# A change to a kernel

A Trainium2 kernel in raw Bass. Each change is traced through the code before it is run; then its result is given, and at the end why.

## The inputs

From the reference program:

~~~python
kernel_name = 'mk_sandwich_d2_jaxref_r8_96af5b'
~~~

The reference program's inputs, by name, type and shape:

~~~text
L0_attn_hidden_states: float32 [2, 512, 512]
L0_attn_in_proj_w: float32 [10304, 512]
L0_attn_conv_weight: float32 [6144, 4]
L0_attn_conv_bias: float32 [6144]
L0_attn_dt_bias: float32 [64]
L0_attn_A_log: float32 [64]
L0_attn_D: float32 [64]
L0_attn_norm_weight: float32 [4096]
L0_attn_out_proj_w: float32 [512, 4096]
L0_ffn_gate_t: int32 [1792, 512]
L0_ffn_up_t: int32 [1792, 512]
L0_ffn_down_t: int32 [512, 1792]
L0_ffn_gate_s: float32 [1792]
L0_ffn_up_s: float32 [1792]
L0_ffn_down_s: float32 [512]
L1_attn_Wq: float32 [512, 512]
L1_attn_bq: float32 [512]
L1_attn_Wk: float32 [512, 512]
L1_attn_bk: float32 [512]
L1_attn_Wv: float32 [512, 512]
L1_attn_bv: float32 [512]
L1_attn_Wo: float32 [512, 512]
L1_attn_bo: float32 [512]
L1_ffn_gate_w: float32 [512, 8]
L1_ffn_expert_w: float32 [8, 512, 512]
~~~

## The kernel

This version passes the check below. Parts that the changes do not touch are left out, as marked.

~~~python
import numpy as np
import concourse.bass as bass
from concourse import mybir
from concourse.alu_op_type import AluOpType as ALU
from contextlib import ExitStack
F32 = mybir.dt.float32
F32R = mybir.dt.float32r
BF16 = mybir.dt.bfloat16
I32 = mybir.dt.int32
U32 = mybir.dt.uint32
ACT = mybir.ActivationFunctionType
AX = mybir.AxisListType.X
P = 128
DM = 512
KT = DM // P
NB, L = 2, 512
NT = NB * L // P
CH = L // P
EPS = 1e-5
H, HP, NS, G, KC = 64, 64, 128, 8, 4
HG = H // G
GI = HG * HP
CT = GI // P + 2
JB, JC = CT - 2, CT - 1
FF = 1792
FT = FF // P
FP = FT // 2
AH, HD = 32, 16
AT = DM // P
HT = P // HD
NE = 8
STAGES = 4
class Count:
    def __init__(self, sem):
        self.sem, self.n = sem, 0
    def inc(self, instruction):
        self.n += 1
        instruction.then_inc(self.sem, 1)
        return self.n
def program(nc, hidden, w_conv, w_gate, w_dt, conv_w, conv_b, dt_bias, A_log, Dskip, norm_w, w_out,
            ff_gu, ff_dn, gate_s, up_s, down_s, wq, wk, bqk, wv, bv, wo, bo, gate_w, expert_w, out):
    ctx = ExitStack()
    with ctx:
        def sb(name, shape, dt=F32, stack=ctx):
            return stack.enter_context(nc.sbuf_tensor(name, shape, dt))
        def sem(name):
            return ctx.enter_context(nc.semaphore(name))
        banks = ctx.enter_context(nc.psum_tensor("banks", [P, 8, 512], F32))
        def bk(i):
            return banks[:, i, :]
        x = sb("x", [P, NT, DM])
        acc = sb("acc", [P, NT, DM])
        xTh = sb("xTh", [P, KT, NB * L], F32R)
        xTl = sb("xTl", [P, KT, NB * L], F32R)
# ... lines 55 to 57 left out
        after = sb("after", [P, P], F32R)
        mhalf = sb("mhalf", [P, NT])
        epsc = sb("epsc", [P, 1])
        stats = sb("stats", [P, NT, 6])
        mv = sb("mv", [P, NT, 2])
        ve = sb("ve", [P, NT])
        rs = sb("rs", [P, NT])
        A = ExitStack()
        def sa(name, shape, dt=F32):
            return sb(name, shape, dt, A)
# ... lines 68 to 104 left out
        B = ExitStack()
        def sf(name, shape, dt=F32):
            return sb(name, shape, dt, B)
# ... lines 108 to 114 left out
        dsb = sf("dsb", [P, DM])
# ... lines 116 to 121 left out
        C = ExitStack()
        def sc(name, shape, dt=F32):
            return sb(name, shape, dt, C)
# ... lines 125 to 155 left out
        D = ExitStack()
        def sd(name, shape, dt=F32):
            return sb(name, shape, dt, D)
# ... lines 159 to 171 left out
        we = sd("we", [P, NT, NE])
        D.close()
        x_in = sem("x_in")
        small_in = sem("small_in")
        wc_in, wg_in, wo_in, x_again = (sem(s) for s in ("wc_in", "wg_in", "wo_in", "x_again"))
        wc_hi, wc_lo, wg_hi, wg_lo, wo_hi, wo_lo, wo_scaled, wdt_hi, wdt_lo = (sem(s) for s in (
            "wc_hi", "wc_lo", "wg_hi", "wg_lo", "wo_hi", "wo_lo", "wo_scaled", "wdt_hi", "wdt_lo"))
        ynT_lo, wc_lo2 = sem("ynT_lo"), sem("wc_lo2")
        consts = sem("consts")
        nsem = {w: sem(f"norm_{w}") for w in ("dve", "var", "rstd", "xn", "tr", "hi", "lo")}
        dt_ps, dt_dve, dt_act, dt_cum = sem("dt_ps"), sem("dt_dve"), sem("dt_act"), sem("dt_cum")
        par_ready, cur_ready = sem("par_ready"), sem("cur_ready")
        acc_clear = sem("acc_clear")
# ... lines 185 to 188 left out
        m_ready, yo_ready, yo_used, yi_ready, y_part, y_ready = (sem(s) for s in ("m_ready", "yo_ready", "yo_used", "yi_ready", "y_part", "y_ready"))
        st_ready, state_ready, ss_ready, ssv_ready, rg_ready = (sem(s) for s in ("st_ready", "state_ready", "ss_ready", "ssv_ready", "rg_ready"))
        gate_ready, tg_ready, gate_used, yn_ready, yn_tr, o_ready, out_added = (sem(s) for s in ("gate_ready", "tg_ready", "gate_used", "yn_ready", "yn_tr", "o_ready", "out_added"))
        gu_in, dn_in, gu_cast, dn_cast, f_small, f_dve, f_clear, fsc_ready = (sem(s) for s in ("gu_in", "dn_in", "gu_cast", "dn_cast", "f_small", "f_dve", "f_clear", "fsc_ready"))
        hid_f, hid_hi = sem("hid_f"), sem("hid_hi")
        gate_ps, up_ps, f_tanh, f_part, hid_ready, down_ps, down_added = (sem(s) for s in ("gate_ps", "up_ps", "f_tanh", "f_part", "hid_ready", "down_ps", "down_added"))
        a_small, aq_in, awr_in, v_ps, v_f, v_hi, v_ready, sel_ready = (sem(s) for s in (
# ... lines 196 to 202 left out
        at_ps, at_hi, at_lo, ao_ps, ao_ready = (sem(s) for s in ("at_ps", "at_hi", "at_lo", "ao_ps", "ao_ready"))
        r_in, lg_ps, r_dve, r_act, r_iota, d_clear, ex_ps, ex_added = (sem(s) for s in ("r_in", "lg_ps", "r_dve", "r_act", "r_iota", "d_clear", "ex_ps", "ex_added"))
        ew_in = [sem("ew_in0"), sem("ew_in1")]
        e_hi, e_lo, rw_hi, rw_lo = (sem(s) for s in ("e_hi", "e_lo", "rw_hi", "rw_lo"))
        stored = sem("stored")
        block = ctx.enter_context(nc.Block())
        def block_done(eng, q):
            if q == 1:
                eng.wait_ge(out_added, G * NT)
            elif q == 2:
                eng.wait_ge(f_dve, 1 + NT)
            elif q == 3:
                eng.wait_ge(ao_ready, NT)
            elif q == 4:
                eng.wait_ge(ex_added, NT + NE * NT)
        def norm_wait(eng, q, what, n):
            eng.wait_ge(nsem[what], (max(2 * q - 1, 0) if what in ("var", "rstd") else NT * q) + n)
        norm_steps = Count(nsem["dve"])
        def conv_stage(group):
            t = xbc[:, :, :].rearrange("p a b -> p (a b)") if group == 0 else x[:, :, :].rearrange("p a b -> p (a b)")
            return t[:, 0:KT * CT * P].rearrange("p (k c) -> p k c", k=KT)
        gate_stage, out_stage = x[:, 0:KT, :], x[:, KT:2 * KT, :]
        def pair(ap):
            return ap.rearrange("p (h c) -> p h c", h=HG)
        def products(o, terms, first=True, last=True):
            terms = [t for ah, al, bh, bl in terms for t in ((ah, bh), (ah, bl), (al, bh))]
            for n, (a, b) in enumerate(terms):
                m = nc.tensor.matmul(o, a, b, start=first and n == 0, stop=last and n == len(terms) - 1)
            return m
        def low(eng, o, full, high):
            return eng.tensor_tensor(o, full, high.bitcast(F32), ALU.subtract)
        def hid_part(t, q):
            return t[:, q % 2, q // 2 * L:(q // 2 + 1) * L]
        def conv_tiles(s, last):
            if s in (0, 1, 2):
                return (CT + 2 * s, CT + 2 * s + 1)
            if s in (4, 5, 6) and not last:
                return (NB * CT + 2 * (s - 4), NB * CT + 2 * (s - 4) + 1)
            return ()
        CONV_BANKS = (0, 2)
        def conv_made(g, s, last):
            return NB * CT * g + CT + sum(len(conv_tiles(r, last)) for r in range(s))
        def entered(g, i):
            return (CH - 1) * NB * g + (CH - 1) * (i // CH)
        UNITS = 16 * NB
        PREP = {s + 1: s for s in range(10)}
        def stacked(b, n):
            return (qs, ks)[n // 4][:, b, n % 4, :]
        def passes_ahead(t, s, last):
            piece = PREP.get(s % 16) if s < UNITS else None
            if piece is None or (last and s >= 16):
                return None
            return ((t, 1) if s < 16 else (t + 1, 0)) + (piece,)
        def group_steps(eng, step):
            for s in range(NT):
                step(0, s, True, False)
            with eng.Fori(1, G - 1) as g:
                for s in range(NT):
                    step(g, s, False, False)
            for s in range(NT + 2):
                step(G - 1, s, False, True)
        def heads(row):
            return cur[:, row, :].unsqueeze(2).to_broadcast([P, HG, HP])
        @block.sync
        def _(sp):
# ... lines 268 to 280 left out
            with sp.Fori(0, G - 1) as g:
                sp.wait_ge(wg_lo, KT * g + KT)
                sp.wait_ge(wo_lo, KT * g + KT)
                sp.dma_start(conv_stage(1), w_conv[bass.ds(g + 1, 1)]).then_inc(wc_in, 16)
                sp.wait_ge(wc_lo, 2 * g + KT + 2)
                sp.wait_ge(wc_lo2, 2 * g + KT + 2)
                sp.dma_start(gate_stage, w_gate[bass.ds(g + 1, 1)]).then_inc(wg_in, 16)
                sp.dma_start(out_stage, w_out[bass.ds(g + 1, 1)]).then_inc(wo_in, 16)
            sp.wait_ge(wg_lo, KT * G)
            sp.wait_ge(wo_lo, KT * G)
            for i in range(NT):
                sp.dma_start(x[:, i, :], hidden[i * P:(i + 1) * P, :]).then_inc(x_again, 16)
            if STAGES >= 2:
                sp.wait_ge(h_ready, NB * CT * G)
                sp.dma_start(gur[:, :, :, :, :], ff_gu[0]).then_inc(gu_in, 16)
                sp.dma_start(dnr[:, :, :], ff_dn[0]).then_inc(dn_in, 16)
                block_done(sp, 1)
                sp.dma_start(gus[:, 0, :], gate_s).then_inc(f_small, 16)
                sp.dma_start(gus[:, 1, :], up_s).then_inc(f_small, 16)
                sp.dma_start(dsb[:, :], down_s.partition_broadcast(P)).then_inc(f_small, 16)
                with sp.Fori(0, FP - 1) as f:
                    sp.wait_ge(gu_cast, KT * f + KT)
                    sp.dma_start(gur[:, :, :, :, :], ff_gu[bass.ds(f + 1, 1)]).then_inc(gu_in, 16)
                    sp.wait_ge(dn_cast, 2 * f + 2)
                    sp.dma_start(dnr[:, :, :], ff_dn[bass.ds(f + 1, 1)]).then_inc(dn_in, 16)
            if STAGES >= 3:
                sp.wait_ge(down_ps, NT * FP)
                sp.dma_start(awr, wv).then_inc(awr_in, 16)
                sp.dma_start(aqr[:, 0, :, :], wq[0]).then_inc(aq_in, 16)
# ... lines 310 to 315 left out
                with sp.Fori(0, AT - 1) as t:
                    sp.wait_ge(aq_lo, 2 * t + 2)
                    sp.dma_start(aqr[:, 0, :, :], wq[bass.ds(t + 1, 1)]).then_inc(aq_in, 16)
                    sp.dma_start(aqr[:, 1, :, :], wk[bass.ds(t + 1, 1)]).then_inc(aq_in, 16)
            if STAGES >= 4:
                sp.wait_ge(s_ready, 16 * NB * AT)
# ... lines 322 to 324 left out
                with sp.Fori(0, NE // 2 - 1) as e:
                    for s in range(2):
                        sp.wait_ge(e_lo, 2 * KT * e + KT * (s + 1))
                        sp.dma_start(ew[:, s, :, :], expert_w[bass.ds(2 * e + 2 + s, 1)]).then_inc(ew_in[s], 16)
            for i in range(NT):
                norm_wait(sp, STAGES, "xn", i + 1)
                sp.dma_start(out[i * P:(i + 1) * P, :], x[:, i, :]).then_inc(stored, 16)
            sp.wait_ge(stored, 16 * NT)
        def norm_vector(q):
            d = norm_steps
            def moments(src):
                for i in range(NT):
                    at = d.inc(nc.vector.bn_stats(stats[:, i, :], src[:, i, :]))
                nc.vector.wait_ge(d.sem, at)
                for i in range(NT):
                    at = d.inc(nc.vector.bn_aggr(mv[:, i, :], stats[:, i, :]))
                nc.vector.wait_ge(d.sem, at)
                nc.vector.tensor_scalar(ve[:, :], mv[:, :, 1], EPS, None, ALU.add).then_inc(nsem["var"], 1)
            if q > 0:
                block_done(nc.vector, q)
                moments(acc)
                if q == 1:
                    nc.vector.wait_ge(x_again, 16 * NT)
                norm_wait(nc.vector, q, "rstd", 1)
                for i in range(NT):
                    at = d.inc(nc.vector.tensor_scalar(acc[:, i, :], acc[:, i, :], mv[:, i, 0:1], rs[:, i:i + 1],
                                                       ALU.subtract, ALU.mult))
                    nc.vector.wait_ge(d.sem, at)
                    ins = nc.vector.tensor_tensor(x[:, i, :], x[:, i, :], acc[:, i, :], ALU.add)
                    if q == STAGES:
                        ins.then_inc(nsem["xn"], 1)
                    else:
                        at = d.inc(ins)
                nc.vector.wait_ge(d.sem, d.n)
            else:
                nc.vector.wait_ge(x_in, 16 * NT)
            if q < STAGES:
                moments(x)
                norm_wait(nc.vector, q, "rstd", 2 if q else 1)
                for i in range(NT + 1):
                    if i < NT:
                        nc.vector.tensor_scalar(acc[:, i, :], x[:, i, :], mv[:, i, 0:1], rs[:, i:i + 1],
                                                ALU.subtract, ALU.mult).then_inc(nsem["xn"], 1)
                    if i >= 1:
                        norm_wait(nc.vector, q, "hi", i)
                        low(nc.vector, xTl[:, :, (i - 1) * P:i * P], bk((i - 1) % 2).rearrange("p (k t) -> p k t", k=KT),
                            xTh[:, :, (i - 1) * P:i * P]).then_inc(nsem["lo"], 1)
        def norm_pool(q):
            for r in range((q > 0) + (q < STAGES)):
                norm_wait(nc.gpsimd, q, "var", r + 1)
                nc.gpsimd.tensor_tensor(rs[:, :], ve[:, :], mhalf[:, :], ALU.pow).then_inc(nsem["rstd"], 1)
        def norm_tensor(q):
            for i in range(NT):
                norm_wait(nc.tensor, q, "xn", i + 1)
                if i >= 2:
                    norm_wait(nc.tensor, q, "lo", i - 1)
                for k in range(KT):
                    mmi = nc.tensor.transpose(bk(i % 2)[:, k * P:(k + 1) * P], acc[:, i, k * P:(k + 1) * P], ident[:, :])
                mmi.then_inc(nsem["tr"], 1)
        def norm_scalar(q):
            for i in range(NT):
                norm_wait(nc.scalar, q, "tr", i + 1)
                nc.scalar.copy(xTh[:, :, i * P:(i + 1) * P],
                               bk(i % 2).rearrange("p (k t) -> p k t", k=KT)).then_inc(nsem["hi"], 1)
        @block.gpsimd
        def _(pool):
            pool.memset(ones[:, :], 1.0).then_inc(consts, 1)
            pool.memset(mhalf[:, :], -0.5).then_inc(consts, 1)
            pool.memset(epsc[:, :], EPS).then_inc(consts, 1)
            pool.wait_ge(consts, 3)
            pool.affine_select(out=ident[:, :], in_=ones[:, :], compare_op=ALU.is_equal, fill=0.0, base=0,
                               pattern=[[-1, P]], channel_multiplier=1).then_inc(consts, 1)
            pool.affine_select(out=upto[:, :], in_=ones[:, :], compare_op=ALU.is_ge, fill=0.0, base=0,
                               pattern=[[1, P]], channel_multiplier=-1).then_inc(consts, 1)
            pool.affine_select(out=after[:, :], in_=ones[:, :], compare_op=ALU.is_gt, fill=0.0, base=0,
                               pattern=[[-1, P]], channel_multiplier=1).then_inc(consts, 1)
            norm_pool(0)
            def decays(i):
                for part, a in enumerate((ah, al)):
                    m = pool.tensor_tensor(am[:, part, :, :], a[:, i, :].bitcast(F32).unsqueeze(2).to_broadcast([P, HG, P]),
                                           upto[:, :].unsqueeze(1).to_broadcast([P, HG, P]), ALU.mult)
                m.then_inc(am_ready, 1)
            pool.wait_ge(consts, 6)
            for k in range(KT):
                pool.wait_ge(wc_hi, k + 1)
                low(pool, wcl[:, k, :], conv_stage(0)[:, k, :], wch[:, k, :]).then_inc(wc_lo, 1)
            norm_wait(pool, 0, "tr", NT)
            pool.memset(acc[:, :, :], 0.0).then_inc(acc_clear, 1)
            def step(g, s, first, last):
                if s < NT and not (last and s == NT - 1):
# ... lines 415 to 441 left out
                if s < NT:
                    if not (first and s == 0):
                        pool.wait_ge(y_ready, NT * g + s)
                    pool.tensor_tensor(pair(xd[:, :]), src, heads(5 * NT), ALU.mult).then_inc(xd_ready, 1)
                if not (first and s == 0) and s <= NT:
                    n = NT * g + s
                    pool.wait_ge(ss_ready, n)
                    pool.tensor_tensor(ssv[:, i % 2:i % 2 + 1], ss[:, i % 2:i % 2 + 1], epsc[:, :],
                                       ALU.add).then_inc(ssv_ready, 1)
                    pool.wait_ge(ssv_ready, n)
                    pool.tensor_tensor(rg[:, i % 2:i % 2 + 1], ssv[:, i % 2:i % 2 + 1], mhalf[:, 0:1],
                                       ALU.pow).then_inc(rg_ready, 1)
                if s == 3 and not last:
                    for k in (2, 3):
                        pool.wait_ge(wc_hi, KT * g + KT + k + 1)
                        low(pool, wcl[:, k, :], conv_stage(1)[:, k, :], wch[:, k, :]).then_inc(wc_lo, 1)
                if s == NT - 1 and not last:
                    gate_low(g + 1)
            def gate_low(g):
                for k in range(KT):
                    pool.wait_ge(wg_hi, KT * g + k + 1)
                    low(pool, wgl[:, k, :], gate_stage[:, k, :], wgh[:, k, :]).then_inc(wg_lo, 1)
            pool.wait_ge(ah_ready, 1)
            decays(0)
            gate_low(0)
            group_steps(pool, step)
            norm_pool(1)
            if STAGES >= 2:
                norm_wait(pool, 1, "tr", NT)
                pool.memset(acc[:, :, :], 0.0).then_inc(f_clear, 1)
                norm_pool(2)
            if STAGES >= 3:
                pool.memset(futf[:, :], 0.0).then_inc(sel_ready, 1)
                pool.wait_ge(sel_ready, 1)
                pool.affine_select(out=futf[:, :], in_=futf[:, :], compare_op=ALU.is_ge, fill=-1e30, base=0,
                                   pattern=[[-1, P]], channel_multiplier=1).then_inc(sel_ready, 1)
                for k in range(KT):
                    pool.wait_ge(aw_hi, k + 1)
                    low(pool, awl[:, k, :], awr[:, k, :], awh[:, k, :]).then_inc(aw_lo, 1)
                for t in range(AT):
                    for w in range(2):
                        pool.wait_ge(aq_hi, 2 * t + w + 1)
                        low(pool, aql[:, w, :, :], aqr[:, w, :, :], aqh[:, w, :, :]).then_inc(aq_lo, 1)
                    if t == 0:
                        for k in range(KT):
                            pool.wait_ge(aw_hi, KT + k + 1)
                            low(pool, awl[:, k, :], awr[:, k, :], awh[:, k, :]).then_inc(aw_lo, 1)
                norm_pool(3)
            if STAGES >= 4:
                norm_wait(pool, 3, "tr", NT)
                pool.wait_ge(rw_hi, 1)
                low(pool, rwl[:, :, :], rw[:, :, :], rwh[:, :, :]).then_inc(rw_lo, 1)
                pool.iota(which[:, :], pattern=[[1, NE]], base=0, channel_multiplier=0,
                          allow_small_or_imprecise_dtypes=True).then_inc(r_iota, 1)
                pool.memset(acc[:, :, :], 0.0).then_inc(d_clear, 1)
                with pool.Fori(0, NE // 2) as e:
                    for s in range(2):
                        for k in range(KT):
                            pool.wait_ge(e_hi, 2 * KT * e + KT * s + k + 1)
                            low(pool, ewl[:, s, k, :], ew[:, s, k, :], ewh[:, s, k, :]).then_inc(e_lo, 1)
                norm_pool(4)
        @block.scalar
        def _(act):
            act.wait_ge(wc_in, 16)
# ... lines 506 to 519 left out
            def first_tap(n, q):
                act.wait_ge(h_ready, n + 1)
                if not (isinstance(n, int) and n < 2):
                    act.wait_ge(xbc_ready, n - 1)
                nc.scalar.activation(tap[:, q % 2, :], bk(CONV_BANKS[q % 2]), ACT.Identity,
                                     bias=parg[:, CT * KC + q:CT * KC + q + 1],
                                     scale=parg[:, KC * q + KC - 1:KC * q + KC]).then_inc(tap0, 1)
            def tanh(n, q):
                act.wait_ge(taps, 3 * n + 3)
                if not (isinstance(n, int) and n < 1):
                    act.wait_ge(xbc_ready, n)
                nc.scalar.activation(th[:, :], tap[:, q % 2, :], ACT.Tanh).then_inc(tanh_ready, 1)
# ... lines 532 to 575 left out
            def gate_high(g):
                act.wait_ge(wg_in, 16 * g + 16)
                for k in range(KT):
                    nc.scalar.copy(wgh[:, k, :], gate_stage[:, k, :]).then_inc(wg_hi, 1)
                act.wait_ge(wo_in, 16 * g + 16)
                for k in range(KT):
                    nc.scalar.activation(out_stage[:, k, :], out_stage[:, k, :], ACT.Copy,
                                         scale=parg[:, CT * KC + CT + k:CT * KC + CT + k + 1]).then_inc(wo_scaled, 1)
# ... lines 584 to 591 left out
                def hidden_pair(f):
                    act.wait_ge(up_ps, 4 * f + 1)
                    act.wait_ge(gu_in, 16 * f + 16)
                    for k in range(KT):
                        nc.scalar.copy(gu[:, k, :, :, :], gur[:, k, :, :, :]).then_inc(gu_cast, 1)
                    act.wait_ge(fsc_ready, f + 1)
                    for q in range(4):
                        act.wait_ge(gate_ps, 4 * f + q + 1)
                        nc.scalar.activation(fth[:, q % 2, :], bk(q % 2), ACT.Tanh,
                                             scale=fscg[:, 0, q % 2:q % 2 + 1]).then_inc(f_tanh, 1)
                        if q == 2:
                            act.wait_ge(dn_in, 16 * f + 16)
                            for k in range(2):
                                nc.scalar.copy(dn[:, k, :], dnr[:, k, :]).then_inc(dn_cast, 1)
                        if q % 2:
                            for r in (q - 1, q):
                                act.wait_ge(hid_f, 4 * f + r + 1)
                                nc.scalar.copy(hid_part(hidh, r), hidf[:, r % 2, :]).then_inc(hid_hi, 1)
# ... lines 610 to 612 left out
                def weights(t):
                    act.wait_ge(qk_ps, 4 * t) if not isinstance(t, int) else None
                    act.wait_ge(aq_in, 32 * t + 32)
                    for w in range(2):
                        nc.scalar.copy(aqh[:, w, :, :], aqr[:, w, :, :]).then_inc(aq_hi, 1)
# ... lines 618 to 629 left out
                def prepare(t, b, piece):
                    m = NB * t + b
                    if piece < 2:
                        if piece == 0:
                            act.wait_ge(bias_ready, t + 1)
                        act.wait_ge(qk_ps, 2 * m + piece + 1)
                        nc.scalar.activation(qf[:, piece, :], bk(7), ACT.Identity, bias=abg[:, piece:piece + 1],
                                             scale=HD ** -0.5 if piece == 0 else 1.0).then_inc(qk_f, 1)
                    elif piece % 2 == 0:
                        act.wait_ge(st_ps, 8 * m + piece - 1)
                        nc.scalar.copy(stacked(b, piece - 2), bk(7)).then_inc(st_out, 1)
# ... lines 641 to 690 left out
        def _(dve):
# ... lines 692 to 699 left out
            def chain(ins):
                d.inc(ins)
                dve.wait_ge(dt_dve, d.n)
# ... lines 703 to 719 left out
            def taps_of(g):
                nc.vector.tensor_copy(parg[:, :], par[:, bass.ds(g, 1), :].rearrange("p a b -> p (a b)")).then_inc(par_ready, 1)
            def decays_of(g):
                a = per[:, 0:NT, bass.ds(HG * g, HG)]
                nc.vector.tensor_copy(ah[:, :, :], a).then_inc(a_ready, 1)
                dve.wait_ge(a_ready, g + 1)
                low(nc.vector, al[:, :, :], a, ah[:, :, :]).then_inc(ah_ready, 1)
            def convolve(n, q):
                dve.wait_ge(tap0, n + 1)
                for k in range(KC - 2, -1, -1):
                    sh = KC - 1 - k
                    if sh > 1:
                        dve.wait_ge(taps, 3 * n + sh - 1)
                    nc.vector.scalar_tensor_tensor(tap[:, q % 2, sh:L], bk(CONV_BANKS[q % 2])[:, 0:L - sh],
                                                   parg[:, KC * q + k:KC * q + k + 1],
                                                   tap[:, q % 2, sh:L], ALU.mult, ALU.add).then_inc(taps, 1)
            def silu(n, q, b):
                dve.wait_ge(tanh_ready, n + 1)
                nc.vector.scalar_tensor_tensor(xbc[:, q, b * L:(b + 1) * L], th[:, :], 1.0,
                                               tap[:, q % 2, :], ALU.add, ALU.mult).then_inc(xbc_ready, 1)
            def step(g, s, first, last):
# ... lines 741 to 781 left out
                if not (first and s == 0) and s <= NT:
# ... lines 783 to 798 left out
                    if c < CH - 1:
# ... lines 800 to 804 left out
                        else:
                            dve.wait_ge(sdec_ready, (CH - 2) * NB * g + (CH - 2) * (i // CH) + c)
                            nc.vector.tensor_tensor(state[:, :], bk(6), state[:, :], ALU.add).then_inc(state_ready, 1)
                if tiles:
                    silu(n0 + tiles[0], tiles[0] % CT, tiles[0] // CT % NB)
                    convolve(n0 + tiles[1], tiles[1] % CT)
                if s < NT:
                    dve.wait_ge(tg_ready, NT * g + s + 1)
                    nc.vector.scalar_tensor_tensor(sg[:, s % 2, :], sg[:, s % 2, :], 1.0, bk(0), ALU.add,
                                                   ALU.mult).then_inc(gate_used, 1)
                if tiles:
                    silu(n0 + tiles[1], tiles[1] % CT, tiles[1] // CT % NB)
                i = s - 2
                if not (first and s < 2):
                    dve.wait_ge(o_ready, NT * g + i + 1)
                    nc.vector.tensor_tensor(acc[:, i % NT, :], acc[:, i % NT, :], bk(1), ALU.add).then_inc(out_added, 1)
            taps_of(0)
            decays_of(0)
            for q in range(CT):
                convolve(q, q)
                silu(q, q, 0)
            group_steps(dve, step)
            norm_vector(1)
            if STAGES >= 2:
                dve.wait_ge(f_small, 48)
                nc.vector.tensor_scalar(fsc[:, 0, :], gus[:, 0, :], 0.5, None, ALU.mult).then_inc(f_dve, 1)
                dve.wait_ge(f_dve, 1)
                nc.vector.tensor_tensor(fsc[:, 1, :], fsc[:, 0, :], gus[:, 1, :], ALU.mult).then_inc(f_part, 1)
                dve.wait_ge(f_part, 1)
                dve.sem_inc(down_added, 4)
                dve.wait_ge(f_clear, 1)
                def add_down(f, b):
                    for i in range(b * CH, (b + 1) * CH):
                        dve.wait_ge(down_ps, NT * f + i + 1)
                        nc.vector.tensor_tensor(acc[:, i, :], acc[:, i, :], bk(4 + i % 4), ALU.add).then_inc(down_added, 1)
                def hid_low(f, q):
                    dve.wait_ge(hid_hi, 4 * f + q + 1)
                    low(nc.vector, hid_part(hidl, q), hidf[:, q % 2, :], hid_part(hidh, q)).then_inc(hid_ready, 1)
                def hidden_pair(f, first):
                    if not first:
                        dve.wait_ge(hid_ready, 4 * f)
                    nc.vector.tensor_copy(fscg[:, :, :], fsc[:, :, bass.ds(2 * f, 2)]).then_inc(fsc_ready, 1)
                    for q in range(4):
                        dve.wait_ge(f_tanh, 4 * f + q + 1)
                        if not (first and q < 2):
                            dve.wait_ge(hid_ready, 4 * f + q - 1)
                        nc.vector.scalar_tensor_tensor(fh[:, q % 2, :], fth[:, q % 2, :], 1.0, bk(q % 2), ALU.add,
                                                       ALU.mult).then_inc(f_part, 1)
                        dve.wait_ge(f_part, 4 * f + q + 2)
                        dve.wait_ge(up_ps, 4 * f + q + 2)
                        nc.vector.scalar_tensor_tensor(hidf[:, q % 2, :], fh[:, q % 2, :],
                                                       fscg[:, 1, q % 2:q % 2 + 1], bk(2 + q % 2),
                                                       ALU.mult, ALU.mult).then_inc(hid_f, 1)
                        if q % 2:
                            hid_low(f, q - 1)
                            hid_low(f, q)
                        if q == 1 and not first:
                            add_down(f - 1, 1)
                    add_down(f, 0)
                hidden_pair(0, True)
                with dve.Fori(1, FP) as f:
                    hidden_pair(f, False)
                add_down(FP - 1, 1)
                dve.wait_ge(down_added, 4 + NT * FP)
                for i in range(NT):
                    nc.vector.tensor_tensor(acc[:, i, :], acc[:, i, :], dsb[:, :], ALU.mult).then_inc(f_dve, 1)
                norm_vector(2)
            if STAGES >= 3:
                dve.wait_ge(sel_ready, 2)
                s = Count(sel_ready)
                s.n = 2
                def step(ins):
                    s.inc(ins)
                    dve.wait_ge(sel_ready, s.n)
# ... lines 879 to 909 left out
                def biases(t):
                    dve.wait_ge(qk_f, 4 * t) if not isinstance(t, int) else None
                    nc.vector.tensor_copy(abg[:, :], abqk[:, :, bass.ds(t, 1)].rearrange("p a b -> p (a b)")).then_inc(bias_ready, 1)
                def prepare(t, b, piece):
                    m = NB * t + b
                    if piece < 2:
                        dve.wait_ge(qk_f, 2 * m + piece + 1)
                        nc.vector.tensor_copy(qh[:, piece, :], qf[:, piece, :]).then_inc(qk_h, 1)
                        dve.wait_ge(qk_h, 2 * m + piece + 1)
                        low(nc.vector, ql[:, piece, :], qf[:, piece, :], qh[:, piece, :]).then_inc(qk_l, 1)
                    elif piece % 2:
                        dve.wait_ge(st_ps, 8 * m + piece - 1)
                        nc.vector.tensor_copy(stacked(b, piece - 2), bk(7)).then_inc(st_out2, 1)
# ... lines 923 to 968 left out
                for i in range(NT + 1):
                    if i < NT:
                        dve.wait_ge(at_hi, i + 1)
                        low(nc.vector, attTl[:, i % 2, :], bk(i % 2), attTh[:, i % 2, :]).then_inc(at_lo, 1)
                    if i >= 1:
                        dve.wait_ge(ao_ps, i)
                        nc.vector.tensor_tensor(acc[:, i - 1, :], bk(6 + (i - 1) % 2), abo[:, :], ALU.add).then_inc(ao_ready, 1)
                norm_vector(3)
            if STAGES >= 4:
                dve.wait_ge(lg_ps, 1)
                r = Count(r_dve)
                def rstep(ins, wait=True):
                    r.inc(ins)
                    if wait:
                        dve.wait_ge(r_dve, r.n)
# ... lines 984 to 1000 left out
                rstep(nc.vector.tensor_tensor(we[:, :, :], oh[:, 0, :, :], oh[:, 1, :, :], ALU.add))
                dve.wait_ge(d_clear, 1)
                dve.sem_inc(ex_added, NT)
                with dve.Fori(0, NE // 2) as e:
                    for s in range(2):
                        for i in range(NT):
                            dve.wait_ge(ex_ps, 2 * NT * e + NT * s + i + 1)
                            nc.vector.scalar_tensor_tensor(acc[:, i, :], bk(i), we[:, i, bass.ds(2 * e + s, 1)],
                                                           acc[:, i, :], ALU.mult, ALU.add).then_inc(ex_added, 1)
                norm_vector(4)
        @block.tensor
        def _(pe):
            mat = nc.tensor.matmul
            pe.sem_inc(up_ps, 1)
            pe.wait_ge(consts, 6)
            norm_tensor(0)
            norm_wait(pe, 0, "lo", NT)
            pe.wait_ge(wdt_lo, 1)
            for i in range(NT):
# ... lines 1020 to 1027 left out
            def convolved(n, q, b):
                ch, tok = slice(q * P, (q + 1) * P), slice(b * L, (b + 1) * L)
                products(bk(CONV_BANKS[q % 2]), [(wch[:, k, ch], wcl[:, k, ch], xTh[:, k, tok], xTl[:, k, tok])
                                                 for k in range(KT)]).then_inc(h_ready, 1)
            def step(g, s, first, last):
# ... lines 1033 to 1112 left out
                if not (first and s < 2):
                    if s == 2:
                        pe.wait_ge(wo_lo, KT * g + KT)
                    if not (first and s == 2):
                        pe.wait_ge(out_added, NT * g + i)
                    pe.wait_ge(ynT_lo, NT * g + i + 1)
                    products(bk(1), [(ynTh[:, k * P:(k + 1) * P], ynTl[:, k * P:(k + 1) * P], woh[:, k, :], wol[:, k, :])
# ... lines 1120 to 1124 left out
                convolved(q, q, 0)
            group_steps(pe, step)
            if STAGES >= 2:
                norm_tensor(1)
                norm_wait(pe, 1, "lo", NT)
                def gate_up(f, b, first):
                    tok = slice(b * L, (b + 1) * L)
                    for ft in range(2):
                        q = 2 * b + ft
                        if not (first and q < 2):
                            pe.wait_ge(hid_f, 4 * f + q - 1)
                        for w, done in ((0, gate_ps), (1, up_ps)):
                            for k in range(KT):
                                for part in (xTh, xTl):
                                    m = mat(bk(2 * w + ft), gu[:, k, ft, w, :], part[:, k, tok],
                                            start=(k == 0 and part is xTh), stop=(k == KT - 1 and part is xTl))
                            m.then_inc(done, 1)
                def down(f, b):
                    pe.wait_ge(hid_ready, 4 * f + 2 * b + 2)
                    for i in range(b * CH, (b + 1) * CH):
                        pe.wait_ge(down_added, NT * f + i + 1)
                        for k in range(2):
                            for part in (hidh, hidl):
                                m = mat(bk(4 + i % 4), part[:, k, i * P:(i + 1) * P], dn[:, k, :],
                                        start=(k == 0 and part is hidh), stop=(k == 1 and part is hidl))
                        m.then_inc(down_ps, 1)
                def hidden_pair(f, first):
                    pe.wait_ge(gu_cast, KT * f + KT)
                    gate_up(f, 0, first)
                    if not first:
                        down(f - 1, 1)
                    gate_up(f, 1, first)
                    pe.wait_ge(dn_cast, 2 * f + 2)
                    down(f, 0)
# ... lines 1159 to 1261 left out
                def stream(i):
                    return lambda wh, wl: [(xTh[:, k, i * P:(i + 1) * P], xTl[:, k, i * P:(i + 1) * P], wh[:, k, :], wl[:, k, :])
                                           for k in range(KT)]
# ... lines 1265 to 1274 left out
def kernel(**inputs):
# ... lines 1276 to 1278 left out
    def rows(w):
        return w.T.reshape(KT, P, -1).transpose(1, 0, 2)
# ... lines 1281 to 1283 left out
    def by_group(x, b, c):
        return np.concatenate([m.reshape(G, -1, *m.shape[1:]) for m in (x, b, c)], 1)
# ... lines 1286 to 1318 left out
    args = {k: nc.dram_tensor(f"in_{k}", v.shape, mybir.dt.from_np(v.dtype), kind="ExternalInput").ap()
            for k, v in arrays.items()}
    out = nc.dram_tensor("out", (NB * L, DM), F32, kind="ExternalOutput").ap()
# ... lines 1322 to 1325 left out
~~~

## The check

Each version is built for the chip and then run in the instruction-level simulator with its race detector on. The run must end, and the outputs must be finite and agree with the reference within bounds. A version can fail by a data race, a semaphore race, a deadlock, NaN or inf, wrong values, a read of memory that it has not written, or a refusal by the build. The simulator fills memory that was never written with NaN and refuses most reads of bytes that still belong to an earlier tile.

## Change 1, to the kernel above

~~~diff
--- before.py
+++ after.py
@@ -58,10 +58,10 @@
         after = sb("after", [P, P], F32R)
         mhalf = sb("mhalf", [P, NT])
         epsc = sb("epsc", [P, 1])
-        stats = sb("stats", [P, NT, 6])
-        mv = sb("mv", [P, NT, 2])
-        ve = sb("ve", [P, NT])
-        rs = sb("rs", [P, NT])
+        stats = sb("stats", [P, 2, NT, 6])
+        mv = sb("mv", [P, 2, NT, 2])
+        ve = sb("ve", [P, 2, NT])
+        rs = sb("rs", [P, 2, NT])
         A = ExitStack()
         def sa(name, shape, dt=F32):
             return sb(name, shape, dt, A)
@@ -178,7 +178,7 @@
             "wc_hi", "wc_lo", "wg_hi", "wg_lo", "wo_hi", "wo_lo", "wo_scaled", "wdt_hi", "wdt_lo"))
         ynT_lo, wc_lo2 = sem("ynT_lo"), sem("wc_lo2")
         consts = sem("consts")
-        nsem = {w: sem(f"norm_{w}") for w in ("dve", "var", "rstd", "xn", "tr", "hi", "lo")}
+        nsem = {w: sem(f"norm_{w}") for w in ("dve", "var0", "var1", "rstd0", "rstd1", "out", "x", "xn", "tr", "hi", "lo")}
         dt_ps, dt_dve, dt_act, dt_cum = sem("dt_ps"), sem("dt_dve"), sem("dt_act"), sem("dt_cum")
         par_ready, cur_ready = sem("par_ready"), sem("cur_ready")
         acc_clear = sem("acc_clear")
@@ -189,7 +189,7 @@
         m_ready, yo_ready, yo_used, yi_ready, y_part, y_ready = (sem(s) for s in ("m_ready", "yo_ready", "yo_used", "yi_ready", "y_part", "y_ready"))
         st_ready, state_ready, ss_ready, ssv_ready, rg_ready = (sem(s) for s in ("st_ready", "state_ready", "ss_ready", "ssv_ready", "rg_ready"))
         gate_ready, tg_ready, gate_used, yn_ready, yn_tr, o_ready, out_added = (sem(s) for s in ("gate_ready", "tg_ready", "gate_used", "yn_ready", "yn_tr", "o_ready", "out_added"))
-        gu_in, dn_in, gu_cast, dn_cast, f_small, f_dve, f_clear, fsc_ready = (sem(s) for s in ("gu_in", "dn_in", "gu_cast", "dn_cast", "f_small", "f_dve", "f_clear", "fsc_ready"))
+        gu_in, dn_in, gu_cast, dn_cast, f_small, f_scaled, f_dve, f_clear, fsc_ready = (sem(s) for s in ("gu_in", "dn_in", "gu_cast", "dn_cast", "f_small", "f_scaled", "f_dve", "f_clear", "fsc_ready"))
         hid_f, hid_hi = sem("hid_f"), sem("hid_hi")
         gate_ps, up_ps, f_tanh, f_part, hid_ready, down_ps, down_added = (sem(s) for s in ("gate_ps", "up_ps", "f_tanh", "f_part", "hid_ready", "down_ps", "down_added"))
         a_small, aq_in, awr_in, v_ps, v_f, v_hi, v_ready, sel_ready = (sem(s) for s in (
@@ -206,17 +206,17 @@
         e_hi, e_lo, rw_hi, rw_lo = (sem(s) for s in ("e_hi", "e_lo", "rw_hi", "rw_lo"))
         stored = sem("stored")
         block = ctx.enter_context(nc.Block())
-        def block_done(eng, q):
+        def tile_done(eng, q, i):
             if q == 1:
-                eng.wait_ge(out_added, G * NT)
+                eng.wait_ge(out_added, (G - 1) * NT + i + 1)
             elif q == 2:
-                eng.wait_ge(f_dve, 1 + NT)
+                eng.wait_ge(f_scaled, i + 1)
             elif q == 3:
-                eng.wait_ge(ao_ready, NT)
+                eng.wait_ge(ao_ready, i + 1)
             elif q == 4:
-                eng.wait_ge(ex_added, NT + NE * NT)
+                eng.wait_ge(ex_added, NE * NT + i + 1)
         def norm_wait(eng, q, what, n):
-            eng.wait_ge(nsem[what], (max(2 * q - 1, 0) if what in ("var", "rstd") else NT * q) + n)
+            eng.wait_ge(nsem[what], NT * (q - 1 if what in ("var0", "rstd0", "out", "x") else q) + n)
         norm_steps = Count(nsem["dve"])
         def conv_stage(group):
             t = xbc[:, :, :].rearrange("p a b -> p (a b)") if group == 0 else x[:, :, :].rearrange("p a b -> p (a b)")
@@ -294,7 +294,7 @@
                 sp.wait_ge(h_ready, NB * CT * G)
                 sp.dma_start(gur[:, :, :, :, :], ff_gu[0]).then_inc(gu_in, 16)
                 sp.dma_start(dnr[:, :, :], ff_dn[0]).then_inc(dn_in, 16)
-                block_done(sp, 1)
+                tile_done(sp, 1, NT - 1)
                 sp.dma_start(gus[:, 0, :], gate_s).then_inc(f_small, 16)
                 sp.dma_start(gus[:, 1, :], up_s).then_inc(f_small, 16)
                 sp.dma_start(dsb[:, :], down_s.partition_broadcast(P)).then_inc(f_small, 16)
@@ -327,52 +327,64 @@
                         sp.wait_ge(e_lo, 2 * KT * e + KT * (s + 1))
                         sp.dma_start(ew[:, s, :, :], expert_w[bass.ds(2 * e + 2 + s, 1)]).then_inc(ew_in[s], 16)
             for i in range(NT):
-                norm_wait(sp, STAGES, "xn", i + 1)
+                norm_wait(sp, STAGES, "x", i + 1)
                 sp.dma_start(out[i * P:(i + 1) * P, :], x[:, i, :]).then_inc(stored, 16)
             sp.wait_ge(stored, 16 * NT)
-        def norm_vector(q):
+        def norm_round(q, n):
             d = norm_steps
-            def moments(src):
-                for i in range(NT):
-                    at = d.inc(nc.vector.bn_stats(stats[:, i, :], src[:, i, :]))
+            moments = []
+            lag = 2 if q else 0
+            if q and n < NT:
+                tile_done(nc.vector, q, n)
+                d.inc(nc.vector.bn_stats(stats[:, 0, n, :], acc[:, n, :]))
+                moments.append((0, n))
+            i = n - lag
+            if q < STAGES and 0 <= i < NT:
+                nc.vector.wait_ge(x_in, 16 * NT) if q == 0 else norm_wait(nc.vector, q, "x", i + 1)
+                d.inc(nc.vector.bn_stats(stats[:, 1, i, :], x[:, i, :]))
+                moments.append((1, i))
+            at = d.n
+            i = n - 1
+            if q and 0 <= i < NT:
+                norm_wait(nc.vector, q, "rstd0", i + 1)
+                nc.vector.tensor_scalar(acc[:, i, :], acc[:, i, :], mv[:, 0, i, 0:1], rs[:, 0, i:i + 1],
+                                        ALU.subtract, ALU.mult).then_inc(nsem["out"], 1)
+            i = n - lag - 1
+            if q < STAGES and 0 <= i < NT:
+                norm_wait(nc.vector, q, "rstd1", i + 1)
+                nc.vector.tensor_scalar(acc[:, i, :], x[:, i, :], mv[:, 1, i, 0:1], rs[:, 1, i:i + 1],
+                                        ALU.subtract, ALU.mult).then_inc(nsem["xn"], 1)
+            if moments:
                 nc.vector.wait_ge(d.sem, at)
-                for i in range(NT):
-                    at = d.inc(nc.vector.bn_aggr(mv[:, i, :], stats[:, i, :]))
+                for w, i in moments:
+                    at = d.inc(nc.vector.bn_aggr(mv[:, w, i, :], stats[:, w, i, :]))
                 nc.vector.wait_ge(d.sem, at)
-                nc.vector.tensor_scalar(ve[:, :], mv[:, :, 1], EPS, None, ALU.add).then_inc(nsem["var"], 1)
-            if q > 0:
-                block_done(nc.vector, q)
-                moments(acc)
-                if q == 1:
-                    nc.vector.wait_ge(x_again, 16 * NT)
-                norm_wait(nc.vector, q, "rstd", 1)
-                for i in range(NT):
-                    at = d.inc(nc.vector.tensor_scalar(acc[:, i, :], acc[:, i, :], mv[:, i, 0:1], rs[:, i:i + 1],
-                                                       ALU.subtract, ALU.mult))
-                    nc.vector.wait_ge(d.sem, at)
-                    ins = nc.vector.tensor_tensor(x[:, i, :], x[:, i, :], acc[:, i, :], ALU.add)
-                    if q == STAGES:
-                        ins.then_inc(nsem["xn"], 1)
-                    else:
-                        at = d.inc(ins)
-                nc.vector.wait_ge(d.sem, d.n)
-            else:
-                nc.vector.wait_ge(x_in, 16 * NT)
-            if q < STAGES:
-                moments(x)
-                norm_wait(nc.vector, q, "rstd", 2 if q else 1)
-                for i in range(NT + 1):
-                    if i < NT:
-                        nc.vector.tensor_scalar(acc[:, i, :], x[:, i, :], mv[:, i, 0:1], rs[:, i:i + 1],
-                                                ALU.subtract, ALU.mult).then_inc(nsem["xn"], 1)
-                    if i >= 1:
-                        norm_wait(nc.vector, q, "hi", i)
-                        low(nc.vector, xTl[:, :, (i - 1) * P:i * P], bk((i - 1) % 2).rearrange("p (k t) -> p k t", k=KT),
-                            xTh[:, :, (i - 1) * P:i * P]).then_inc(nsem["lo"], 1)
-        def norm_pool(q):
-            for r in range((q > 0) + (q < STAGES)):
-                norm_wait(nc.gpsimd, q, "var", r + 1)
-                nc.gpsimd.tensor_tensor(rs[:, :], ve[:, :], mhalf[:, :], ALU.pow).then_inc(nsem["rstd"], 1)
+                for w, i in moments:
+                    nc.vector.tensor_scalar(ve[:, w, i:i + 1], mv[:, w, i, 1:2], EPS, None,
+                                            ALU.add).then_inc(nsem[("var0", "var1")[w]], 1)
+        ROUNDS = NT + 3
+        def norm_low(q, i):
+            norm_wait(nc.vector, q, "hi", i + 1)
+            low(nc.vector, xTl[:, :, i * P:(i + 1) * P], bk(i % 2).rearrange("p (k t) -> p k t", k=KT),
+                xTh[:, :, i * P:(i + 1) * P]).then_inc(nsem["lo"], 1)
+        def norm_vector(q, start=0):
+            lag = 4 if q else 2
+            for n in range(start, NT + lag + 1 if q < STAGES else ROUNDS):
+                norm_round(q, n)
+                if q < STAGES and n >= lag and n - lag < NT:
+                    norm_low(q, n - lag)
+        def norm_pool(q, n):
+            i = n - 1
+            if q and n < NT:
+                norm_wait(nc.gpsimd, q, "var0", n + 1)
+                nc.gpsimd.tensor_tensor(rs[:, 0, n:n + 1], ve[:, 0, n:n + 1], mhalf[:, 0:1], ALU.pow).then_inc(nsem["rstd0"], 1)
+            if q and 0 <= i < NT:
+                norm_wait(nc.gpsimd, q, "out", i + 1)
+                nc.gpsimd.tensor_tensor(x[:, i, :], x[:, i, :], acc[:, i, :], ALU.add).then_inc(nsem["x"], 1)
+            i = n - 2 if q else n
+            if q < STAGES and 0 <= i < NT:
+                norm_wait(nc.gpsimd, q, "var1", i + 1)
+                nc.gpsimd.tensor_tensor(rs[:, 1, i:i + 1], ve[:, 1, i:i + 1], mhalf[:, 0:1], ALU.pow).then_inc(nsem["rstd1"], 1)
         def norm_tensor(q):
             for i in range(NT):
                 norm_wait(nc.tensor, q, "xn", i + 1)
@@ -398,7 +410,8 @@
                                pattern=[[1, P]], channel_multiplier=-1).then_inc(consts, 1)
             pool.affine_select(out=after[:, :], in_=ones[:, :], compare_op=ALU.is_gt, fill=0.0, base=0,
                                pattern=[[-1, P]], channel_multiplier=1).then_inc(consts, 1)
-            norm_pool(0)
+            for n in range(NT):
+                norm_pool(0, n)
             def decays(i):
                 for part, a in enumerate((ah, al)):
                     m = pool.tensor_tensor(am[:, part, :, :], a[:, i, :].bitcast(F32).unsqueeze(2).to_broadcast([P, HG, P]),
@@ -457,6 +470,10 @@
                         low(pool, wcl[:, k, :], conv_stage(1)[:, k, :], wch[:, k, :]).then_inc(wc_lo, 1)
                 if s == NT - 1 and not last:
                     gate_low(g + 1)
+                if last and s >= 3:
+                    if s == 3:
+                        pool.wait_ge(x_again, 16 * NT)
+                    norm_pool(1, s - 3)
             def gate_low(g):
                 for k in range(KT):
                     pool.wait_ge(wg_hi, KT * g + k + 1)
@@ -465,11 +482,16 @@
             decays(0)
             gate_low(0)
             group_steps(pool, step)
-            norm_pool(1)
+            for n in range(NT - 1, ROUNDS):
+                norm_pool(1, n)
             if STAGES >= 2:
                 norm_wait(pool, 1, "tr", NT)
                 pool.memset(acc[:, :, :], 0.0).then_inc(f_clear, 1)
-                norm_pool(2)
+                for i in range(NT):
+                    pool.wait_ge(down_added, 4 + NT * (FP - 1) + i + 1)
+                    pool.tensor_tensor(acc[:, i, :], acc[:, i, :], dsb[:, :], ALU.mult).then_inc(f_scaled, 1)
+                for n in range(ROUNDS):
+                    norm_pool(2, n)
             if STAGES >= 3:
                 pool.memset(futf[:, :], 0.0).then_inc(sel_ready, 1)
                 pool.wait_ge(sel_ready, 1)
@@ -486,7 +508,8 @@
                         for k in range(KT):
                             pool.wait_ge(aw_hi, KT + k + 1)
                             low(pool, awl[:, k, :], awr[:, k, :], awh[:, k, :]).then_inc(aw_lo, 1)
-                norm_pool(3)
+                for n in range(ROUNDS):
+                    norm_pool(3, n)
             if STAGES >= 4:
                 norm_wait(pool, 3, "tr", NT)
                 pool.wait_ge(rw_hi, 1)
@@ -499,7 +522,8 @@
                         for k in range(KT):
                             pool.wait_ge(e_hi, 2 * KT * e + KT * s + k + 1)
                             low(pool, ewl[:, s, k, :], ew[:, s, k, :], ewh[:, s, k, :]).then_inc(e_lo, 1)
-                norm_pool(4)
+                for n in range(ROUNDS):
+                    norm_pool(4, n)
         @block.scalar
         def _(act):
             act.wait_ge(wc_in, 16)
@@ -818,13 +842,15 @@
                 if not (first and s < 2):
                     dve.wait_ge(o_ready, NT * g + i + 1)
                     nc.vector.tensor_tensor(acc[:, i % NT, :], acc[:, i % NT, :], bk(1), ALU.add).then_inc(out_added, 1)
+                    if last and i >= 0:
+                        norm_round(1, i)
             taps_of(0)
             decays_of(0)
             for q in range(CT):
                 convolve(q, q)
                 silu(q, q, 0)
             group_steps(dve, step)
-            norm_vector(1)
+            norm_vector(1, NT)
             if STAGES >= 2:
                 dve.wait_ge(f_small, 48)
                 nc.vector.tensor_scalar(fsc[:, 0, :], gus[:, 0, :], 0.5, None, ALU.mult).then_inc(f_dve, 1)
@@ -865,9 +891,6 @@
                 with dve.Fori(1, FP) as f:
                     hidden_pair(f, False)
                 add_down(FP - 1, 1)
-                dve.wait_ge(down_added, 4 + NT * FP)
-                for i in range(NT):
-                    nc.vector.tensor_tensor(acc[:, i, :], acc[:, i, :], dsb[:, :], ALU.mult).then_inc(f_dve, 1)
                 norm_vector(2)
             if STAGES >= 3:
                 dve.wait_ge(sel_ready, 2)
@@ -973,7 +996,8 @@
                     if i >= 1:
                         dve.wait_ge(ao_ps, i)
                         nc.vector.tensor_tensor(acc[:, i - 1, :], bk(6 + (i - 1) % 2), abo[:, :], ALU.add).then_inc(ao_ready, 1)
-                norm_vector(3)
+                        norm_round(3, i - 1)
+                norm_vector(3, NT)
             if STAGES >= 4:
                 dve.wait_ge(lg_ps, 1)
                 r = Count(r_dve)
@@ -1001,13 +1025,20 @@
                 rstep(nc.vector.tensor_tensor(we[:, :, :], oh[:, 0, :, :], oh[:, 1, :, :], ALU.add))
                 dve.wait_ge(d_clear, 1)
                 dve.sem_inc(ex_added, NT)
-                with dve.Fori(0, NE // 2) as e:
+                def add_expert(e, s, i):
+                    dve.wait_ge(ex_ps, 2 * NT * e + NT * s + i + 1)
+                    nc.vector.scalar_tensor_tensor(acc[:, i, :], bk(i), we[:, i, bass.ds(2 * e + s, 1)],
+                                                   acc[:, i, :], ALU.mult, ALU.add).then_inc(ex_added, 1)
+                with dve.Fori(0, NE // 2 - 1) as e:
                     for s in range(2):
                         for i in range(NT):
-                            dve.wait_ge(ex_ps, 2 * NT * e + NT * s + i + 1)
-                            nc.vector.scalar_tensor_tensor(acc[:, i, :], bk(i), we[:, i, bass.ds(2 * e + s, 1)],
-                                                           acc[:, i, :], ALU.mult, ALU.add).then_inc(ex_added, 1)
-                norm_vector(4)
+                            add_expert(e, s, i)
+                for s in range(2):
+                    for i in range(NT):
+                        add_expert(NE // 2 - 1, s, i)
+                        if s == 1:
+                            norm_round(4, i)
+                norm_vector(4, NT)
         @block.tensor
         def _(pe):
             mat = nc.tensor.matmul
@@ -1125,6 +1156,7 @@
                 convolved(q, q, 0)
             group_steps(pe, step)
             if STAGES >= 2:
+                tile_done(pe, 1, NT - 1)
                 norm_tensor(1)
                 norm_wait(pe, 1, "lo", NT)
                 def gate_up(f, b, first):
~~~

### Trace

1. The hunks in order.
- `stats`, `mv`, `ve`, `rs` gain a dimension of 2, about 320 bytes per partition.
- `nsem` gets `var0`, `var1`, `rstd0`, `rstd1`, `out`, `x`; `f_scaled` is new.
- `block_done` becomes `tile_done(eng, q, i)`; `norm_wait` gets new offsets.
- SP waits on `tile_done(sp, 1, NT - 1)` and, at the end, on `x`.
- `norm_vector` is split into `norm_round`, `norm_low` and `norm_vector(q, start=0)`; `norm_pool(q, n)` works per tile and takes over the residual add into `x`.
- The Pool body calls `norm_pool` inside the last group's steps and takes over the `dsb` multiply of `acc`.
- The Vector body calls `norm_round(1, i)`, `norm_round(3, i - 1)` and `norm_round(4, i)` inside earlier loops, then `norm_vector(q, NT)`; the last expert pair is peeled.
- PE gets `tile_done(pe, 1, NT - 1)` before `norm_tensor(1)`, which writes banks 0 and 1.

2. Semaphore offsets. NT = 8. `var0`, `rstd0`, `out` and `x` occur for q = 1..4 and use base 8(q-1). `var1`, `rstd1`, `xn`, `tr`, `hi` and `lo` occur for q = 0..3 and use base 8q. The final SP wait on `x` is 24 + i + 1, and x reaches 32. The counts agree.

3. Norm 0. Is anything starved? Vector round n does `bn_stats` on x[n], then for i = n-1 waits `rstd1` >= n, which Pool gives after `var1` >= n from round n-1. `norm_vector(0)` starts at 0 with lag 2 and runs n = 0..10. `norm_low(0, n-2)` at n = 2 waits `hi` >= 1. That needs `tr` 1 and `xn` 1, which round 1 issued. The last is n = 9, tile 7. PE at i = 2 waits `lo` >= 1, given at n = 2. After norm 0, `lo`, `hi`, `tr` and `xn` are all 8.

4. Same-engine hazards in `norm_round`. `bn_aggr` reads `stats` after `wait_ge(d.sem, at)`, and the `ve` op reads `mv` after the second such wait. The later `tensor_scalar` reading `mv` comes after that wait too. The Trainium skill's VectorE page says the DRAIN does not protect a same-engine read after write, so these waits matter, and they are present. `acc[i]` is overwritten by the `xn` op only after `x` >= i+1, which Pool raises after reading `acc[i]`. That hazard is covered.

5. Norm 1 inside the last group. Vector at s = 2 adds tile 0, `out_added` reaches 56+1, and `tile_done` waits for 57. At s = 5, round 3 needs `rstd0` 3, `x` 2 and `rstd1` 1. Pool gives those in `norm_pool(1, 2)`, called in its step s = 5, whose printed waits (`y_ready` 61, `ss_ready` 61, `ssv_ready` 61) concern tile 4 and sit before the end of Vector's step 5. Part of those steps is left out, but the printed lines show no cycle. Pool runs n = 0..6 in the steps (s = 3..9), then `range(7, 11)`; no n is skipped. `x_again` is waited for at s = 3, and SP issues it after `wg_lo` and `wo_lo` reach 32; PE's own wait at s == 2 needs that same `wo_lo`. The reload of x is ordered before Pool's add.

6. Banks 0 and 1 before `norm_tensor(1)`. Since `xn` now rises before the last output add, does PE overwrite a bank still being read? `tile_done(pe, 1, 7)` waits `out_added` >= 64, the last bank 1 read; the bank 0 reads at `gate_used` precede it on Vector. That closes the question.

7. Norm 1's tail. Vector has run rounds 0..7 at s = 2..9, through `norm_round` only. Then `norm_vector(1, NT)` has lag = 4 and `range(8, 13)`, so n = 8, 9, 10, 11, 12. Does every tile get its low part? `norm_low(q, n - lag)` is guarded by `n >= lag and n - lag < NT`:
- n = 8: tile 4; n = 9: tile 5; n = 10: tile 6; n = 11: tile 7; n = 12: tile 8, excluded.

Tiles 0..3 would belong to n = 4..7, which were run as bare `norm_round(1, i)` calls inside `step`. The printed addition there is only `if last and i >= 0: norm_round(1, i)`. `norm_low` is a new name, and the diff calls it only in `norm_vector`; unprinted lines are unchanged and cannot contain it.

8. Values at that point. `lo` is 8. PE in `norm_tensor(1)`: i = 0 and i = 1 need only `xn` 9 and 10, so `tr` reaches 10 and ACT raises `hi` to 10. At i = 2 PE executes `norm_wait(nc.tensor, 1, "lo", 1)`, that is `lo` >= 9. Vector at n = 8 finishes round 8 (Pool's n = 7 supplies `rstd0` 8, `x` 7, `rstd1` 6) and then enters `norm_low(1, 4)`, which waits `hi` >= 8 + 5 = 13. `hi` 13 needs `tr` 13, which needs PE past i = 4, hence `lo` >= 11. Only Vector raises `lo`, and its next increment lies behind the `hi` wait. PE waits for `lo` 9 with `lo` = 8; Vector waits for `hi` 13 with `hi` = 10. The cycle does not depend on timing.

9. Remaining places. The `dsb` multiply on Pool waits `down_added` >= 4 + 48 + i + 1, matching `add_down` for f = 6 in tile order; `dsb` arrival is ordered through Vector's `f_small` wait, and the operands are SBUF, legal for GpSimd. The Pool loop scales all eight tiles before `norm_pool(2, 0)`. Norm 2 starts at 0: n = 4..11 cover tiles 0..7. Norm 3 uses `norm_vector(3, NT)` and would repeat step 7's omission. Norm 4 calls no `norm_low` and runs n = 8..10, enough for `out` of tile 7 at n = 8. `ex_added` thresholds are 64 + i + 1 against the initial 8 plus 56 + i + 1, which match.

10. Weighing. The build has no visible reason to refuse, and no race was found in the printed lines before norm 1's tail. The omission for tiles 0..3 cannot surface as stale `xTl` values, because the waits close a cycle first. The forecast is a hang in norm 1, with PE on `lo` and Vector on `hi`, on every schedule.

Verdict before the run: it deadlocks (chance of passing: 3 in 100).

### Result

The version deadlocked.

~~~text
DeadlockException: Deadlock detected!
simulate(): machine quiescent with 42 timeline(s) still parked — deadlock:
  core 0 I-11363: parked on SemWait { wait: SyncWait { sync_type: semaphore, id: 176, ant_name: Some("gu_cast"), wait_mode: sem_ge_reg, wait_value: None, wait_reg: Some("SP_tmp_127") }, receive_overhead_ns: 0 }
  core 0 I-1735: parked on SemWait { wait: SyncWait { sync_type: semaphore, id: 126, ant_name: Some("norm_tr"), wait_mode: sem_ge_imm, wait_value: Some(11), wait_reg: None }, receive_overhead_ns: 8 }
  core 0 I-4054: parked on SemWait { wait: SyncWait { sync_type: semaphore, id: 127, ant_name: Some("norm_hi"), wait_mode: sem_ge_imm, wait_value: Some(13), wait_reg: None }, receive_overhead_ns: 7 }
[cut]
~~~

## Trying a fix

Steps 7 and 8 found it. The parked wait for `norm_hi` 13 is Vector's `norm_low(1, 4)`; `norm_tr` 11 is ACT's wait for tile 2. PE's `norm_lo` 9 wait is not visible in the cut message. Step 9 notes the same omission in norm 3.

~~~diff
--- before.py
+++ after.py
@@ -370,4 +370,7 @@
         def norm_vector(q, start=0):
             lag = 4 if q else 2
+            if q < STAGES:
+                for i in range(start - lag):
+                    norm_low(q, i)
             for n in range(start, NT + lag + 1 if q < STAGES else ROUNDS):
                 norm_round(q, n)
~~~

Norms 1 and 3 now make low parts 0 to 3 before round 8. Round 7 has already raised `xn` for tiles 0 to 4, so PE and ACT can serve them, and each `lo` frees the next bank. Norms 0 and 2 get an empty range; norm 4 is excluded. Counts reach 8 per norm and no space is added. The remaining risk is a later fault, in the Pool scaling or the peeled experts, that the hang hid. Chance of passing: 86 in 100.

The patched version passed the check.

The run confirms that the hang is gone and, since the outputs agreed, that norms 1 and 3 complete all eight tiles; the patched version was not run on a chip. The patch cures the fault. In norms 1 and 3 it makes the low parts of tiles 0 to 3 after round 7 and before round 8. No left-out line was guessed at.

## Why change 1 failed

The deciding rule comes from the code: a semaphore wait needs an increment that is not behind it. Before the change one loop in `norm_vector` ran over every tile and called `low` for each.

A chip would hang too, since the cycle is fixed by program order; the Trainium skill's page on debugging hangs names unsatisfiable waits as a cause.

The trace in hindsight. Steps 7 and 8 decided it.

Step 5 is false in "`rstd1` 1": `norm_wait` adds NT * q = 8 there, so the value is 9. Step 8 is false in "`rstd1` 6": the value is 14. Neither changes the cycle.

Step 5 leaned on left-out lines for the last group's steps; the first result settles that they complete, since Vector reached `norm_low(1, 4)`. Step 9's omission in norm 3 was not reached in that run; the patched version supplies the missing tiles there through the same loop in `norm_vector`.

To carry over. When a pipelined loop is split so that its early rounds run elsewhere, list for each lagged stage which tiles the remaining range still visits, and see that each skipped tile is done elsewhere, ahead of any wait that cannot be met without it.
